# A change to a kernel

A Trainium2 kernel in raw Bass for eight cores. Each change is traced through the code before it is run; then its result is given, and at the end why.

## The inputs

The reference program's inputs, by name, type and shape, before any split over the cores:

~~~text
x: float32 [8, 256, 1024]
itok_B_0_23: int32 [8]
itok_B_2_6: int32 [8]
itok_B_4_50: int32 [8]
itok_B_3_7: int32 [8]
L0_cond_W: float32 [1024, 1024]
L0_cond_b: float32 [1024]
L0_cond_lora_As: float32 [32, 1024, 16]
L0_cond_lora_Bs: float32 [32, 16, 1024]
L1_cond_W_gate: float32 [2752, 1024]
L1_cond_W_up: float32 [2752, 1024]
L1_cond_W_down: float32 [1024, 2752]
L1_cond_A_gate: float32 [1, 16, 16, 1024]
L1_cond_B_gate: float32 [1, 16, 2752, 16]
L1_cond_A_up: float32 [1, 16, 16, 1024]
L1_cond_B_up: float32 [1, 16, 2752, 16]
L1_cond_A_down: float32 [1, 16, 16, 2752]
L1_cond_B_down: float32 [1, 16, 1024, 16]
L2_cond_A: float32 [64, 1024, 16]
L2_cond_B: float32 [64, 16, 1024]
L3_cond_A: float32 [8, 1024, 16]
L3_cond_B: float32 [8, 16, 1024]
~~~

## The kernel

This version passes the check below.

~~~python
from contextlib import ExitStack
import numpy as np
import concourse.bass as bass
from concourse import mybir
ALU = mybir.AluOpType
ACT = mybir.ActivationFunctionType
F32 = mybir.dt.float32
F32R = mybir.dt.float32r
I32 = mybir.dt.int32
CORES = 8
P = 128
TB, H, F, RANK = 256, 1024, 2752, 16
KH = H // P
FULL = F // P
TAIL = F - FULL * P
NF = FULL + 1
GRP = 4 * RANK
N_L0, N_L1, N_L2, N_L3 = 32, 16, 64, 8
SCALE0, SCALE1 = 2.0, 0.5
assert 2 * TAIL == P and 2 * GRP == P
BLK = KH
UNIT = BLK * P
U_GU = KH
U_TAIL = U_GU + 2 * FULL
U_DT = U_TAIL + 1
U_DN = U_DT + 1
N_UNITS = U_DN + KH * FULL // BLK
assert KH * FULL % BLK == 0 and U_TAIL % 2 == 0
N_LOADS = (N_UNITS + 1) // 2
EARLY = 3
RAWS = 3
RING = 4
G_A0, G_B0, G_AGU, G_BGU, G_AD, G_UA2, G_V, G_BD, G_UR, G_S23, N_GATHERS = range(11)
BGU_PARTS = 4
BGU_COLS = F // BGU_PARTS
assert F % BGU_PARTS == 0
F_A0, F_B0, F_AGU, F_AD, F_A2V, F_BD, F_UR, F_UV, F_S23 = 1, 2, 3, 5, 8, 10, 11, 12, 13
F_BGU = [4, 6, 7, 9]
X_PARTS = [(0, 1), (1, 3), (3, 5), (5, 8)]
W_PARTS = [(0, 0, 2), (0, 2, 4), (0, 4, 6), (0, 6, 8), (1, 0, 4), (1, 4, 8), (2, 0, 8), (3, 0, 8)]
OUT_DVE = [(0, 1), (1, 2), (2, 4)]
OUT_ACT = [(4, 5), (5, 6), (6, 8)]
OUT_ORDER = [0, 4, 1, 5, 2, 3, 6, 7]
assert W_PARTS[-1][0] + 1 <= RING
T_0, T_GU, T_D, T_UV = range(1, 5)
def split_count(u):
    if u <= W_PARTS[-1][0]:
        return sum(w <= u for w, _, _ in W_PARTS)
    return len(W_PARTS) + u - W_PARTS[-1][0]
def part_of(parts, k):
    return [k < b for _, b in parts].index(True)
def ring_index(u):
    return u if u < U_DT else u - 1
def group_count(f, up):
    return KH + 2 * f + (2 if up and f < FULL else 1)
def down_count(m):
    return KH + 2 * FULL + 1 + m + 1
def down_unit(m):
    return U_DN + ((FIRST_TAIL_AT if m == 0 else (m + 1) * FULL - 1) // BLK)
FIRST_TAIL_AT = FULL + 8
TAIL_HI_AT = {1: 19, 2: 9, 3: 10, 4: 9, 5: 10, 6: 9}
FOLD_AT = 9
FOLD_A_AT = 15
N_ZEROED = 8
FIRST_ADD = 2
WARM_UP = 14
WIDE = range(KH - 1)
HIDDEN_LAG = 2
def bgu_part(f):
    return min(((f + 1) * P - 1) // BGU_COLS, BGU_PARTS - 1)
def adapted_layers(nc, x, bias_mask, ids_rule, weights, last_weights, a0, b0, agu, bgu, ad, ua2, v, bd, ur, s23,
                   out):
    with ExitStack() as ctx:
        def sb(name, shape, dt):
            return ctx.enter_context(nc.sbuf_tensor(name, shape, dt))
        def sem(name):
            return ctx.enter_context(nc.semaphore(name))
        x_both = sb("x_both", [P, KH, 2, TB], F32R)
        x1_both = sb("x1_both", [P, KH, 2, TB], F32R)
        act_both = sb("act_both", [P, FULL, 2, TB], F32R)
        xhi, x1hi, acthi = (t[:, :, 0, :] for t in (x_both, x1_both, act_both))
        xlo, x1lo, actlo = (t[:, :, 1, :] for t in (x_both, x1_both, act_both))
        tail_act = sb("tail_act", [P, TB], F32R)
        tail_rows = sb("tail_rows", [P, TB], F32R)
        whi = sb("whi", [P, RING, UNIT], F32R)
        wlo = sb("wlo", [P, RING, UNIT], F32R)
        dt_hi = sb("dt_hi", [P, UNIT], F32R)
        dt_lo = sb("dt_lo", [P, UNIT], F32R)
        raw = sb("raw", [P, RAWS, 2 * UNIT], F32)
        res = sb("res", [P, KH, TB], F32)
        a0_raw = sb("a0_raw", [P, KH * RANK], F32)
        agu_raw = sb("agu_raw", [P, KH * 2 * RANK], F32)
        ad_raw = sb("ad_raw", [P, NF * RANK], F32)
        ua2_raw = sb("ua2_raw", [P, 2 * KH * RANK], F32)
        v_raw = sb("v_raw", [P, KH * RANK], F32)
        b_raw = sb("b_raw", [P, H], F32)
        bgu_raw = sb("bgu_raw", [P, F], F32)
        a_first = sb("a_first", [P, KH, P], F32R)
        agu_f = sb("agu_f", [P, KH, P], F32R)
        ad_f = sb("ad_f", [P, NF, P], F32R)
        b_first = sb("b_first", [P, H], F32R)
        bgu_f = sb("bgu_f", [P, NF * P], F32R)
        fold_low = sb("fold_low", [P, RANK], F32)
        fold_sum = sb("fold_sum", [GRP, RANK], F32)
        fold_hi = sb("fold_hi", [GRP, RANK], F32R)
        fold_rows = sb("fold_rows", [P, RANK], F32R)
        r0 = sb("r0", [P, TB], F32R)
        r_gate = sb("r_gate", [P, TB], F32R)
        r_up = sb("r_up", [P, TB], F32R)
        r_gu = sb("r_gu", [P, TB], F32R)
        r_uv = sb("r_uv", [P, TB], F32R)
        rows_sum = sb("rows_sum", [P, TB], F32)
        rows_hi = sb("rows_hi", [P, TB], F32R)
        gate_act = sb("gate_act", [P, 2, TB], F32)
        hidden = sb("hidden", [P, 2, TB], F32)
        bias_mask_sb = sb("bias_mask_sb", [P, KH + 2], F32)
        bias_sb, mask_sb = bias_mask_sb[:, 0:KH], bias_mask_sb[:, KH:KH + 2]
        warm = sb("warm", [P, 1], F32)
        warm_w = sb("warm_w", [P, P], F32R)
        unit_matrix = sb("unit_matrix", [P, P], F32R)
        warm_x = sb("warm_x", [P, TB], F32R)
        ids_rule_sb = sb("ids_rule_sb", [P, 3, N_GATHERS], I32)
        row_of = sb("row_of", [P, N_GATHERS], I32)
        bgu_rows = sb("bgu_rows", [P, BGU_PARTS], I32)
        bgu_rule = sb("bgu_rule", [P, 2, BGU_PARTS], I32)
        acc = [ctx.enter_context(nc.psum_tensor(f"acc{i}", [P, 2 * TB], F32)) for i in range(4)]
        proj = [ctx.enter_context(nc.psum_tensor(f"proj{i}", [P, 2 * TB], F32)) for i in range(4)]
        out_bank = {0: acc[0], 4: acc[1], 1: acc[2], 5: acc[3], 2: proj[1], 6: proj[2]}
        t0, tgu, td = proj[0], proj[1], proj[2]
        tuv = proj[0][:, 0:TB]
        fold_low_ps, fold_ps = proj[3][0:GRP - RANK, RANK:2 * RANK], proj[3][0:GRP, 0:RANK]
        fold_a_ps = proj[1][:, 0:KH * RANK]
        ids_in = sem("ids_in")
        bias_mask_in = sem("bias_mask_in")
        x_in = [sem(f"x_in{k}") for k in range(len(X_PARTS))]
        first_in = [sem(f"first_in{n}") for n in range(len(W_PARTS) + 2)]
        raw_in = [sem(f"raw_in{s}") for s in range(RAWS)]
        scaled_ids = sem("scaled_ids")
        bgu_ruled = sem("bgu_ruled")
        rows_known = sem("rows_known")
        gathered_bgu = [sem(f"gathered_bgu{n}") for n in range(BGU_PARTS)]
        gathered = [sem(f"gathered{g}") for g in range(N_GATHERS)]
        factor_hi = sem("factor_hi")
        factor_done = sem("factor_done")
        zeroed = sem("zeroed")
        warm_set = sem("warm_set")
        warm_zeroed = sem("warm_zeroed")
        hi_done = sem("hi_done")
        split_done = sem("split_done")
        unit_used = sem("unit_used")
        x_hi = sem("x_hi")
        x_split = sem("x_split")
        x1_part = sem("x1_part")
        x1_done = sem("x1_done")
        x1_hi = sem("x1_hi")
        x1_split = sem("x1_split")
        x2_part = sem("x2_part")
        x2_done = sem("x2_done")
        x2_hi = sem("x2_hi")
        x2_split = sem("x2_split")
        t_full = sem("t_full")
        t_low = sem("t_low")
        t_whole = sem("t_whole")
        t_rounded = sem("t_rounded")
        rows_ready = sem("rows_ready")
        group_done = sem("group_done")
        gate_low = sem("gate_low")
        gate_whole = sem("gate_whole")
        up_low = sem("up_low")
        up_whole = sem("up_whole")
        silu_done = sem("silu_done")
        prod_done = sem("prod_done")
        act_hi = sem("act_hi")
        act_split = sem("act_split")
        fold_full = sem("fold_full")
        fold_copied = sem("fold_copied")
        fold_added = sem("fold_added")
        fold_rounded = sem("fold_rounded")
        fold_ready = sem("fold_ready")
        v_folded = sem("v_folded")
        x4_sum = sem("x4_sum")
        x4_done = sem("x4_done")
        x4_copied = sem("x4_copied")
        unit_made = sem("unit_made")
        out_done = sem("out_done")
        block = ctx.enter_context(nc.Block())
        def copies(factor, g):
            return factor[:, :, g:g + 3 * RANK].rearrange("p k (g r) -> p k g r", g=3)
        def by_tile(t):
            return t.rearrange("p (k r) -> p k r", r=RANK)
        def agu_src(part):
            return by_tile(agu_raw[:, part * KH * RANK:(part + 1) * KH * RANK])
        u_src, a2_src = (by_tile(ua2_raw[:, n * KH * RANK:(n + 1) * KH * RANK]) for n in range(2))
        def bgu_cuts(n):
            lo, hi = n * BGU_COLS, (n + 1) * BGU_COLS
            full = min(hi, FULL * P)
            cuts = [(slice(0, P), bgu_f[:, lo:full], bgu_raw[:, lo:full])]
            if hi > full:
                cuts.append((slice(0, GRP), bgu_f[0:GRP, full:hi], bgu_raw[0:GRP, full:hi]))
                cuts.append((slice(GRP, P), bgu_f[GRP:P, full + TAIL:hi + TAIL], bgu_raw[GRP:P, full:hi]))
            return cuts
        def raw_unit(u):
            return raw[:, (u // 2) % RAWS, (u % 2) * UNIT:(u % 2 + 1) * UNIT]
        @block.sync
        def _(sp):
            def load_x(n):
                k = slice(*X_PARTS[n])
                sp.dma_start(res[:, k, :], x[:, k, :]).then_inc(x_in[n], 16)
            for n, (u, a, b) in enumerate(W_PARTS):
                c = slice(a * P, b * P)
                sp.dma_start(raw_unit(u)[:, c], weights[u // 2][:, u % 2 * UNIT + a * P:u % 2 * UNIT + b * P]
                             ).then_inc(first_in[n], 16)
                if n == 0:
                    load_x(0)
                if n + 1 < len(X_PARTS):
                    load_x(n + 1)
            sp.wait_ge(x_split, len(X_PARTS))
            for u in range(2 * EARLY - 2, 2 * EARLY):
                sp.dma_start(raw_unit(u), weights[u // 2][:, u % 2 * UNIT:(u % 2 + 1) * UNIT]
                             ).then_inc(first_in[len(W_PARTS) + u % 2], 16)
            for q in range(EARLY, N_LOADS):
                s = q % RAWS
                if q >= RAWS:
                    sp.wait_ge(split_done, split_count(2 * (q - RAWS) + 1))
                if 2 * q + 1 < N_UNITS:
                    sp.dma_start(raw[:, s, :], weights[q]).then_inc(raw_in[s], 16)
                else:
                    sp.dma_start(raw[:, s, 0:UNIT], last_weights).then_inc(raw_in[s], 16)
            def store(a, b):
                sp.dma_start(out[:, a:b, :], res[:, a:b, :]).then_inc(out_done, 16)
            sp.wait_ge(x4_done, 2)
            store(0, 2)
            sp.wait_ge(x4_copied, 2)
            store(4, 6)
            sp.wait_ge(x4_done, 3)
            store(2, 4)
            sp.wait_ge(out_done, 16 * 4)
        @block.gpsimd
        def _(pool):
            def gather(g, dst, table):
                rows = dst.shape[0]
                pool.indirect_dma_start(
                    out=dst, out_offset=None, in_=table,
                    in_offset=bass.IndirectOffsetOnAxis(ap=row_of[0:rows, g:g + 1], axis=0)).then_inc(gathered[g], 16)
            def gather_bgu(n):
                pool.indirect_dma_start(
                    out=bgu_raw[:, n * BGU_COLS:(n + 1) * BGU_COLS], out_offset=None,
                    in_=bgu.rearrange("r (n c) -> (r n) c", n=BGU_PARTS),
                    in_offset=bass.IndirectOffsetOnAxis(ap=bgu_rows[:, n:n + 1], axis=0)
                    ).then_inc(gathered_bgu[n], 16)
            pool.dma_start(ids_rule_sb[:], ids_rule).then_inc(ids_in, 16)
            pool.dma_start(bias_mask_sb[:], bias_mask).then_inc(bias_mask_in, 16)
            nc.gpsimd.memset(bgu_rule[:, 0, :], BGU_PARTS).then_inc(bgu_ruled, 1)
            for n in range(BGU_PARTS):
                nc.gpsimd.memset(bgu_rule[:, 1, n:n + 1], n).then_inc(bgu_ruled, 1)
            for t in (a_first[:, :, GRP:P], b_first[:], r_gate[:], r_up[:], bgu_f[:, FULL * P:NF * P], fold_rows[:],
                      fold_low[:], ad_f[:, :, 0:GRP]):
                nc.gpsimd.memset(t.bitcast(F32), 0.0).then_inc(zeroed, 1)
            pool.wait_ge(warm_zeroed, 1)
            nc.gpsimd.affine_select(unit_matrix[:], warm_w[:].bitcast(F32), [[-1, P]], ALU.not_equal,
                                    1.0, base=0, channel_multiplier=1).then_inc(unit_made, 1)
            pool.wait_ge(rows_known, 1)
            gather(G_A0, a0_raw[:], a0)
            gather(G_B0, b_raw[0:GRP], b0)
            gather(G_AGU, agu_raw[:], agu)
            pool.wait_ge(split_done, split_count(4))
            pool.wait_ge(rows_known, 2)
            gather_bgu(0)
            pool.wait_ge(x1_split, 2)
            gather(G_AD, ad_raw[:], ad)
            pool.wait_ge(act_split, 1)
            gather_bgu(1)
            gather(G_BD, b_raw[:], bd)
            pool.wait_ge(act_split, 3)
            gather_bgu(2)
            gather(G_UA2, ua2_raw[:], ua2)
            gather(G_V, v_raw[:], v)
            pool.wait_ge(act_split, 6)
            gather_bgu(3)
            pool.wait_ge(factor_done, F_BGU[-1])
            gather(G_UR, bgu_raw[:, H:2 * H], ur)
            gather(G_S23, bgu_raw[:, 0:H], s23)
        @block.scalar
        def _(act):
            def rounded(dst, src, scale=1.0):
                return nc.scalar.activation(dst, src, ACT.Copy, scale=scale)
            def a_hi(dst, src, scale=1.0):
                n = src.shape[1]
                return rounded(dst, src.unsqueeze(2).to_broadcast([P, n, 3, RANK]), scale)
            def a0_hi():
                act.wait_ge(gathered[G_A0], 16)
                a_hi(copies(a_first, 0), by_tile(a0_raw[:]), SCALE0).then_inc(factor_hi, 1)
            def b0_hi():
                act.wait_ge(zeroed, N_ZEROED)
                act.wait_ge(gathered[G_B0], 16)
                rounded(b_first[0:GRP], b_raw[0:GRP]).then_inc(factor_hi, 1)
            def agu_hi():
                act.wait_ge(gathered[G_AGU], 16)
                a_hi(copies(agu_f, 0), agu_src(0), SCALE1)
                a_hi(copies(agu_f, GRP), agu_src(1), SCALE1).then_inc(factor_hi, 1)
            def bgu_hi(n):
                act.wait_ge(gathered_bgu[n], 16)
                for _, dst, src in bgu_cuts(n):
                    ins = rounded(dst, src)
                ins.then_inc(factor_hi, 1)
            def ad_hi():
                act.wait_ge(gathered[G_AD], 16)
                a_hi(copies(ad_f, GRP), by_tile(ad_raw[:]), SCALE1).then_inc(factor_hi, 1)
            def a2v_hi():
                act.wait_ge(gathered[G_UA2], 16)
                act.wait_ge(gathered[G_V], 16)
                act.wait_ge(t_full, T_0)
                a_hi(copies(a_first, 0), a2_src)
                a_hi(copies(a_first, GRP), by_tile(v_raw[:])).then_inc(factor_hi, 1)
            def fold_parts():
                act.wait_ge(fold_full, 1)
                nc.scalar.activation(fold_low[0:GRP - RANK], fold_low_ps, ACT.Copy).then_inc(fold_copied, 1)
                act.wait_ge(fold_added, 1)
                rounded(fold_hi[:], fold_sum[:]).then_inc(fold_rounded, 1)
            def ur_hi():
                act.wait_ge(gathered[G_UR], 16)
                act.wait_ge(group_done, KH)
                rounded(b_first[:], bgu_raw[:, H:2 * H]).then_inc(factor_hi, 1)
            def uv_hi():
                act.wait_ge(v_folded, 1)
                a_hi(copies(a_first, 0), u_src)
                a_hi(copies(a_first, GRP), by_tile(v_raw[:])).then_inc(factor_hi, 1)
            def bd_hi():
                act.wait_ge(gathered[G_BD], 16)
                rounded(dt_lo[GRP:P], b_raw[GRP:P]).then_inc(factor_hi, 1)
            def s23_hi():
                act.wait_ge(gathered[G_S23], 16)
                act.wait_ge(fold_full, 2)
                rounded(b_first[:], bgu_raw[:, 0:H]).then_inc(factor_hi, 1)
            between = {0: ad_hi, 2: lambda: bgu_hi(1), 6: lambda: bgu_hi(2), 7: a2v_hi, 10: fold_parts,
                       11: lambda: bgu_hi(3), 12: bd_hi, 13: ur_hi, 16: uv_hi, 17: s23_hi}
            def unit_hi(u):
                if u >= N_UNITS:
                    return
                s, q = (u // 2) % RAWS, u // 2
                if q < EARLY:
                    act.wait_ge(first_in[len(W_PARTS) + u % 2], 16)
                else:
                    act.wait_ge(raw_in[s], 16 * (q // RAWS))
                if u == U_DT:
                    dst = dt_hi[:]
                else:
                    r = ring_index(u)
                    if r >= RING:
                        act.wait_ge(unit_used, r - RING + 1)
                    dst = whi[:, r % RING, :]
                rounded(dst, raw_unit(u)).then_inc(hi_done, 1)
            def first_hi(n):
                u, a, b = W_PARTS[n]
                c = slice(a * P, b * P)
                act.wait_ge(first_in[n], 16)
                rounded(whi[:, u, c], raw_unit(u)[:, c]).then_inc(hi_done, 1)
            def round_rows(t, n, rows=slice(0, P)):
                act.wait_ge(t_full, n)
                if n > T_0:
                    act.wait_ge(rows_ready, n - 1)
                if n < T_UV:
                    nc.scalar.activation(rows_sum[rows], t[rows, TB:2 * TB], ACT.Copy).then_inc(t_low, 1)
                    act.wait_ge(t_whole, n)
                    t = rows_sum
                rounded(rows_hi[rows], t[rows]).then_inc(t_rounded, 1)
            def x1_round(m):
                act.wait_ge(x1_done, m + 1)
                rounded(x1hi[:, m, :], res[:, m, :]).then_inc(x1_hi, 1)
            def x2_round(m):
                act.wait_ge(x2_done, m + 1)
                rounded(xhi[:, m, :], res[:, m, :]).then_inc(x2_hi, 1)
            def gate_low_terms(f):
                act.wait_ge(group_done, group_count(f, False))
                if f >= 2:
                    act.wait_ge(prod_done, f - 1)
                nc.scalar.activation(gate_act[:, f % 2, :], acc[2 * (f % 2)][:, TB:2 * TB], ACT.Copy
                                     ).then_inc(gate_low, 1)
            def up_low_terms(f):
                act.wait_ge(group_done, group_count(f, True))
                if f >= 2:
                    act.wait_ge(act_split, f - 1)
                nc.scalar.activation(hidden[:, f % 2, :], acc[2 * (f % 2) + 1][:, TB:2 * TB], ACT.Copy
                                     ).then_inc(up_low, 1)
            def silu(f):
                if f < FULL:
                    act.wait_ge(gate_whole, f + 1)
                    gate = gate_act[:, f % 2, :]
                    nc.scalar.activation(gate, gate, ACT.Silu).then_inc(silu_done, 1)
                else:
                    act.wait_ge(group_done, group_count(f, False))
                    act.wait_ge(prod_done, f - 1)
                    nc.scalar.activation(gate_act[0:TAIL, f % 2, :], acc[2 * (f % 2)][0:TAIL, 0:TB], ACT.Silu
                                         ).then_inc(silu_done, 1)
            def hidden_hi(f):
                act.wait_ge(prod_done, f + 1)
                if f < FULL:
                    rounded(acthi[:, f, :], hidden[:, f % 2, :]).then_inc(act_hi, 1)
                else:
                    rounded(tail_act[0:TAIL, :], hidden[0:TAIL, f % 2, :]).then_inc(act_hi, 1)
                    rounded(tail_rows[0:TAIL, :], hidden[0:TAIL, f % 2, :]).then_inc(act_hi, 1)
            act.wait_ge(warm_set, 1)
            nc.scalar.activation(warm[:], warm[:], ACT.Silu)
            def first_x_hi(n):
                k = slice(*X_PARTS[n])
                act.wait_ge(x_in[n], 16)
                rounded(xhi[:, k, :], res[:, k, :]).then_inc(x_hi, 1)
            for n in range(len(W_PARTS)):
                first_hi(n)
                if n == 0:
                    first_x_hi(0)
                if n + 1 < len(X_PARTS):
                    first_x_hi(n + 1)
                if W_PARTS[n][0] == 2:
                    a0_hi()
            b0_hi()
            round_rows(t0, T_0)
            for m in range(KH):
                if m < KH - 1:
                    unit_hi(m + RING)
                if m == 3:
                    agu_hi()
                x1_round(m)
            unit_hi(KH - 1 + RING)
            bgu_hi(0)
            round_rows(tgu, T_GU)
            for f in range(FULL):
                if f == 0:
                    unit_hi(KH + RING)
                gate_low_terms(f)
                if f:
                    unit_hi(KH + RING + 2 * f)
                silu(f)
                up_low_terms(f)
                unit_hi(KH + RING + 2 * f + 1)
                hidden_hi(f)
                if f in between:
                    between[f]()
            unit_hi(U_DN + 2)
            silu(FULL)
            unit_hi(U_DN + 3)
            hidden_hi(FULL)
            unit_hi(U_DN + 4)
            unit_hi(U_DN + 5)
            round_rows(td, T_D, slice(GRP, P))
            m = 0
            for u in range(U_DN + 6, N_UNITS + RING):
                while m < KH and down_unit(m) + RING == u:
                    x2_round(m)
                    m += 1
                unit_hi(u)
            round_rows(tuv, T_UV)
            for n, (a, b) in enumerate(OUT_ACT):
                act.wait_ge(x4_sum, OUT_ORDER.index(b - 1) + 1)
                nc.scalar.activation(res[:, a:b, :].rearrange("p k n -> p (k n)"), out_bank[a][:, 0:(b - a) * TB],
                                     ACT.Copy).then_inc(x4_copied, 1)
            a, b = OUT_ACT[-1]
            act.wait_ge(x4_copied, len(OUT_ACT))
            act.dma_start(out[:, a:b, :], res[:, a:b, :]).then_inc(out_done, 16)
        @block.vector
        def _(dve):
            def low(dst, src, hi):
                return nc.vector.tensor_tensor(dst, src, hi.bitcast(F32), ALU.subtract)
            def a_lo(dst, src, scale=1.0):
                return nc.vector.scalar_tensor_tensor(dst[:, :, 3 * RANK:GRP], src, scale,
                                                      dst[:, :, 0:RANK].bitcast(F32), ALU.mult, ALU.subtract)
            def b_lo(rows, dst, src):
                return nc.vector.scalar_tensor_tensor(dst, dst.bitcast(F32), mask_sb[rows, 1:2], src, ALU.mult, ALU.add)
            def a0_lo():
                dve.wait_ge(factor_hi, F_A0)
                a_lo(a_first[:, :, 0:GRP], by_tile(a0_raw[:]), SCALE0).then_inc(factor_done, 1)
            def b0_lo():
                dve.wait_ge(factor_hi, F_B0)
                b_lo(slice(0, GRP), b_first[0:GRP], b_raw[0:GRP]).then_inc(factor_done, 1)
            def agu_lo():
                dve.wait_ge(factor_hi, F_AGU)
                a_lo(agu_f[:, :, 0:GRP], agu_src(0), SCALE1)
                a_lo(agu_f[:, :, GRP:P], agu_src(1), SCALE1).then_inc(factor_done, 1)
            def bgu_lo(n):
                dve.wait_ge(factor_hi, F_BGU[n])
                for cut in bgu_cuts(n):
                    ins = b_lo(*cut)
                ins.then_inc(factor_done, 1)
            def ad_lo():
                dve.wait_ge(factor_hi, F_AD)
                a_lo(ad_f[:, :, GRP:P], by_tile(ad_raw[:]), SCALE1).then_inc(factor_done, 1)
            def a2v_lo():
                dve.wait_ge(factor_hi, F_A2V)
                a_lo(a_first[:, :, 0:GRP], a2_src)
                a_lo(a_first[:, :, GRP:P], by_tile(v_raw[:])).then_inc(factor_done, 1)
            def fold_parts():
                dve.wait_ge(fold_copied, 1)
                nc.vector.tensor_tensor(fold_sum[:], fold_ps, fold_low[0:GRP], ALU.add).then_inc(fold_added, 1)
                dve.wait_ge(fold_rounded, 1)
                nc.vector.scalar_tensor_tensor(fold_rows[0:GRP], fold_hi[:].bitcast(F32), mask_sb[0:GRP, 0:1],
                                               fold_sum[:], ALU.mult, ALU.add).then_inc(fold_ready, 1)
            def ur_lo():
                dve.wait_ge(factor_hi, F_UR)
                b_lo(slice(0, P), b_first[:], bgu_raw[:, H:2 * H]).then_inc(factor_done, 1)
            def uv_lo():
                dve.wait_ge(fold_full, 2)
                nc.vector.tensor_tensor(v_raw[:], fold_a_ps, v_raw[:], ALU.add).then_inc(v_folded, 1)
                dve.wait_ge(factor_hi, F_UV)
                a_lo(a_first[:, :, 0:GRP], u_src)
                a_lo(a_first[:, :, GRP:P], by_tile(v_raw[:])).then_inc(factor_done, 1)
            def bd_lo():
                dve.wait_ge(factor_hi, F_BD)
                b_lo(slice(GRP, P), dt_lo[GRP:P], b_raw[GRP:P]).then_inc(factor_done, 1)
            def s23_lo():
                dve.wait_ge(factor_hi, F_S23)
                b_lo(slice(0, P), b_first[:], bgu_raw[:, 0:H]).then_inc(factor_done, 1)
            between = {0: ad_lo, 2: lambda: bgu_lo(1), 6: lambda: bgu_lo(2), 7: a2v_lo, 10: fold_parts,
                       11: lambda: bgu_lo(3), 12: bd_lo, 13: ur_lo, 16: uv_lo, 17: s23_lo}
            def unit_lo(u):
                if u >= N_UNITS:
                    return
                dve.wait_ge(hi_done, split_count(u))
                if u == U_DT:
                    ins = low(dt_lo[0:TAIL], raw_unit(u)[0:TAIL], dt_hi[0:TAIL])
                else:
                    r = ring_index(u) % RING
                    ins = low(wlo[:, r, :], raw_unit(u), whi[:, r, :])
                ins.then_inc(split_done, 1)
            def first_lo(n):
                u, a, b = W_PARTS[n]
                c = slice(a * P, b * P)
                dve.wait_ge(hi_done, n + 1)
                low(wlo[:, u, c], raw_unit(u)[:, c], whi[:, u, c]).then_inc(split_done, 1)
            def sum_rows(t, n, rows=slice(0, P)):
                dve.wait_ge(t_low, n)
                nc.vector.tensor_tensor(rows_sum[rows], t[rows, 0:TB], rows_sum[rows], ALU.add).then_inc(t_whole, 1)
            def rows_of(dst, t, rows=slice(0, P)):
                return nc.vector.scalar_tensor_tensor(dst[rows], rows_hi[rows].bitcast(F32), mask_sb[rows, 0:1],
                                                      t[rows], ALU.mult, ALU.add)
            def x1(m):
                dve.wait_ge(group_done, m + 1)
                done = x1_part if m in WIDE else x1_done
                nc.vector.scalar_tensor_tensor(res[:, m, :], acc[m % 4][:, 0:TB], bias_sb[:, m:m + 1], res[:, m, :],
                                               ALU.add, ALU.add).then_inc(done, 1)
                if m in WIDE:
                    dve.wait_ge(x1_part, m + 1)
                    nc.vector.tensor_tensor(res[:, m, :], acc[m % 4][:, TB:2 * TB], res[:, m, :], ALU.add
                                            ).then_inc(x1_done, 1)
            def x1_low(m):
                dve.wait_ge(x1_hi, m + 1)
                low(x1lo[:, m, :], res[:, m, :], x1hi[:, m, :]).then_inc(x1_split, 1)
            def x2(m):
                dve.wait_ge(group_done, down_count(m))
                done = x2_part if m in WIDE else x2_done
                nc.vector.tensor_tensor(res[:, m, :], acc[m % 4][:, 0:TB], res[:, m, :], ALU.add).then_inc(done, 1)
                if m in WIDE:
                    dve.wait_ge(x2_part, m + 1)
                    nc.vector.tensor_tensor(res[:, m, :], acc[m % 4][:, TB:2 * TB], res[:, m, :], ALU.add
                                            ).then_inc(x2_done, 1)
            def x2_low(m):
                dve.wait_ge(x2_hi, m + 1)
                low(xlo[:, m, :], res[:, m, :], xhi[:, m, :]).then_inc(x2_split, 1)
            def add_high(f, up):
                dve.wait_ge(up_low if up else gate_low, f + 1)
                dst = (hidden if up else gate_act)[:, f % 2, :]
                nc.vector.tensor_tensor(dst, acc[2 * (f % 2) + up][:, 0:TB], dst, ALU.add
                                        ).then_inc(up_whole if up else gate_whole, 1)
            def product(f):
                dve.wait_ge(silu_done, f + 1)
                if f < FULL:
                    dve.wait_ge(up_whole, f + 1)
                    nc.vector.tensor_tensor(hidden[:, f % 2, :], gate_act[:, f % 2, :], hidden[:, f % 2, :],
                                            ALU.mult).then_inc(prod_done, 1)
                else:
                    dve.wait_ge(act_hi, f - 1)
                    nc.vector.tensor_tensor(hidden[0:TAIL, f % 2, :], gate_act[0:TAIL, f % 2, :],
                                            acc[2 * (f % 2)][TAIL:P, 0:TB], ALU.mult).then_inc(prod_done, 1)
            def hidden_lo(f):
                dve.wait_ge(act_hi, f + 1)
                if f < FULL:
                    low(actlo[:, f, :], hidden[:, f % 2, :], acthi[:, f, :]).then_inc(act_split, 1)
                else:
                    low(tail_act[TAIL:P, :], hidden[0:TAIL, f % 2, :], tail_act[0:TAIL, :]).then_inc(act_split, 1)
            nc.vector.memset(warm[:], 0.0).then_inc(warm_set, 1)
            for t in (warm_w, warm_x):
                nc.vector.memset(t[:].bitcast(F32), 0.0).then_inc(warm_zeroed, 1)
            def first_x_lo(n):
                k = slice(*X_PARTS[n])
                dve.wait_ge(x_hi, n + 1)
                low(xlo[:, k, :], res[:, k, :], xhi[:, k, :]).then_inc(x_split, 1)
            def find_rows():
                dve.wait_ge(ids_in, 16)
                nc.vector.tensor_tensor(row_of[:], ids_rule_sb[:, 0, :], ids_rule_sb[:, 1, :], ALU.mult
                                        ).then_inc(scaled_ids, 1)
                dve.wait_ge(scaled_ids, 1)
                nc.vector.tensor_tensor(row_of[:], row_of[:], ids_rule_sb[:, 2, :], ALU.add).then_inc(rows_known, 1)
                dve.wait_ge(rows_known, 1)
                dve.wait_ge(bgu_ruled, 1 + BGU_PARTS)
                nc.vector.tensor_tensor(bgu_rows[:], row_of[:, G_BGU:G_BGU + 1].to_broadcast([P, BGU_PARTS]),
                                        bgu_rule[:, 0, :], ALU.mult).then_inc(scaled_ids, 1)
                dve.wait_ge(scaled_ids, 2)
                nc.vector.tensor_tensor(bgu_rows[:], bgu_rows[:], bgu_rule[:, 1, :], ALU.add).then_inc(rows_known, 1)
            for n in range(len(W_PARTS)):
                first_lo(n)
                if n == 0:
                    first_x_lo(0)
                    find_rows()
                if n + 1 < len(X_PARTS):
                    first_x_lo(n + 1)
                if W_PARTS[n][0] == 2:
                    a0_lo()
            dve.wait_ge(bias_mask_in, 16)
            dve.wait_ge(zeroed, N_ZEROED)
            b0_lo()
            sum_rows(t0, T_0)
            dve.wait_ge(t_rounded, T_0)
            rows_of(r0, rows_sum).then_inc(rows_ready, 1)
            for m in range(KH):
                x1(m)
                if m < KH - 1:
                    unit_lo(m + RING)
                if m == 3:
                    agu_lo()
                x1_low(m)
            unit_lo(KH - 1 + RING)
            bgu_lo(0)
            sum_rows(tgu, T_GU)
            dve.wait_ge(t_rounded, T_GU)
            rows_of(r_gate, rows_sum, slice(0, GRP))
            rows_of(r_up, rows_sum, slice(GRP, P))
            rows_of(r_gu, rows_sum).then_inc(rows_ready, 1)
            for f in range(FULL):
                if f == 0:
                    unit_lo(KH + RING)
                add_high(f, False)
                if f:
                    unit_lo(KH + RING + 2 * f)
                add_high(f, True)
                product(f)
                unit_lo(KH + RING + 2 * f + 1)
                hidden_lo(f)
                if f in between:
                    between[f]()
            unit_lo(U_DN + 2)
            product(FULL)
            unit_lo(U_DN + 3)
            hidden_lo(FULL)
            unit_lo(U_DN + 4)
            unit_lo(U_DN + 5)
            sum_rows(td, T_D, slice(GRP, P))
            dve.wait_ge(t_rounded, T_D)
            rows_of(tail_rows, rows_sum, slice(GRP, P)).then_inc(rows_ready, 1)
            m = 0
            for u in range(U_DN + 6, N_UNITS + RING):
                while m < KH and down_unit(m) + RING == u:
                    x2(m)
                    x2_low(m)
                    m += 1
                unit_lo(u)
            dve.wait_ge(t_rounded, T_UV)
            rows_of(r_uv, tuv).then_inc(rows_ready, 1)
            for a, b in OUT_DVE:
                dve.wait_ge(x4_sum, OUT_ORDER.index(b - 1) + 1)
                y = res[:, a:b, :].rearrange("p k n -> p (k n)")
                nc.vector.tensor_tensor(y, out_bank[a][:, 0:(b - a) * TB], y, ALU.add).then_inc(x4_done, 1)
        @block.tensor
        def _(pe):
            def mm(dst, stationary, moving, start=False, stop=False):
                return pe.matmul(dst, stationary, moving, start=start, stop=stop)
            def unit_ready(u):
                pe.wait_ge(split_done, split_count(u))
            def thrice(dst, u, j, hi, lo, start):
                r, c = ring_index(u) % RING, slice(j * P, (j + 1) * P)
                mm(dst, whi[:, r, c], hi, start)
                mm(dst, whi[:, r, c], lo)
                ins = mm(dst, wlo[:, r, c], hi)
                if j == BLK - 1:
                    ins.then_inc(unit_used, 1)
            def wide(dst, u, j, both, start):
                r, c = ring_index(u) % RING, slice(j * P, (j + 1) * P)
                mm(dst, whi[:, r, c], both.rearrange("p s n -> p (s n)"), start)
                ins = mm(dst[:, 0:TB], wlo[:, r, c], both[:, 0, :])
                if j == BLK - 1:
                    ins.then_inc(unit_used, 1)
            def project(t, factor, both, start, stop):
                return mm(t[:], factor, both.rearrange("p s n -> p (s n)"), start, stop)
            def bank(g):
                return acc[g % 4][:, 0:TB]
            def tile(m):
                return slice(m * P, (m + 1) * P)
            def add_b0(m):
                mm(bank(m), b_first[:, tile(m)], r0[:], stop=True).then_inc(group_done, 1)
            pe.wait_ge(warm_zeroed, 2)
            for _ in range(WARM_UP):
                mm(tgu[:, 0:TB], warm_w[:], warm_x[:], True, True)
            for m in range(KH):
                if m >= 4:
                    pe.wait_ge(x1_done, m - 3)
                if m >= RING:
                    unit_ready(m)
                for k in range(KH):
                    if m < RING:
                        pe.wait_ge(split_done, sum((u, a) <= (m, k) for u, a, _ in W_PARTS))
                    if m == 0:
                        pe.wait_ge(x_split, part_of(X_PARTS, k) + 1)
                    if m in WIDE:
                        wide(acc[m % 4][:], m, k, x_both[:, k], k == 0)
                    else:
                        thrice(bank(m), m, k, xhi[:, k, :], xlo[:, k, :], k == 0)
                if m == 1:
                    pe.wait_ge(factor_done, F_A0)
                    pe.wait_ge(zeroed, N_ZEROED)
                    for k in range(KH):
                        ins = project(t0, a_first[:, k, :], x_both[:, k], k == 0, k == KH - 1)
                    ins.then_inc(t_full, 1)
                if m == FIRST_ADD:
                    pe.wait_ge(factor_done, F_B0)
                    pe.wait_ge(rows_ready, T_0)
                    for late in range(FIRST_ADD):
                        add_b0(late)
                if m >= FIRST_ADD:
                    add_b0(m)
            def gu_block(f, up, k):
                g = 2 * f + up
                if f < FULL:
                    wide(acc[g % 4][:], U_GU + g, k, x1_both[:, k], k == 0)
                else:
                    thrice(bank(g), U_GU + g, k, x1hi[:, k, :], x1lo[:, k, :], k == 0)
            def add_gu(f, up):
                pe.wait_ge(factor_done, F_BGU[bgu_part(f)])
                rows = r_gu if f == FULL else r_up if up else r_gate
                mm(bank(2 * f + up), bgu_f[:, tile(f)], rows[:], stop=True).then_inc(group_done, 1)
            def project_gu(k):
                return project(tgu, agu_f[:, k, :], x1_both[:, k], k == 0, k == KH - 1)
            def project_hidden(f):
                pe.wait_ge(act_split, f + 1)
                if f < FULL:
                    project(td, ad_f[:, f, :], act_both[:, f], f == 0, False)
                else:
                    mm(td[:, 0:TB], ad_f[:, f, :], tail_act[:], stop=True).then_inc(t_full, 1)
            pe.wait_ge(factor_done, F_AGU)
            for k in range(KH):
                pe.wait_ge(x1_split, k + 1)
                ins = project_gu(k)
                if k == KH - 1:
                    ins.then_inc(t_full, 1)
                for up in range(2):
                    if k == 0:
                        unit_ready(U_GU + up)
                    gu_block(0, up, k)
            for f in range(1, NF):
                for up in range(2 if f < FULL else 1):
                    if f >= 2:
                        pe.wait_ge(up_whole if up else gate_whole, f - 1)
                    unit_ready(U_GU + 2 * f + up)
                    for k in range(KH):
                        gu_block(f, up, k)
                    if f == 1 and not up:
                        pe.wait_ge(rows_ready, T_GU)
                        add_gu(0, 0)
                        add_gu(0, 1)
                    add_gu(f, up)
                    if f >= HIDDEN_LAG and not up:
                        if f == HIDDEN_LAG:
                            pe.wait_ge(factor_done, F_AD)
                        project_hidden(f - HIDDEN_LAG)
                if f == FOLD_AT:
                    pe.wait_ge(factor_done, F_A2V)
                    for k in range(KH):
                        ins = mm(proj[3][:, 0:2 * RANK], a_first[:, k, :], a_first[:, k, P - 2 * RANK:P], k == 0,
                                 k == KH - 1)
                    ins.then_inc(fold_full, 1)
                if f == FOLD_A_AT:
                    pe.wait_ge(factor_done, F_UR)
                    pe.wait_ge(fold_ready, 1)
                    for k in range(KH):
                        ins = mm(fold_a_ps[:, k * RANK:(k + 1) * RANK], b_first[:, tile(k)], fold_rows[:], True, True)
                    ins.then_inc(fold_full, 1)
            def add_tail_hi(m):
                mm(bank(m), dt_hi[:, tile(m)], tail_act[:])
            def add_tail_lo(m):
                if m == 0:
                    pe.wait_ge(rows_ready, T_D)
                    pe.wait_ge(factor_done, F_BD)
                mm(bank(m), dt_lo[:, tile(m)], tail_rows[:], stop=True).then_inc(group_done, 1)
            def project_uv(m):
                pe.wait_ge(x2_split, m + 1)
                mm(tuv, a_first[:, m, :], xhi[:, m, :], m == 0)
                return mm(tuv, a_first[:, m, :], xlo[:, m, :], False, m == KH - 1)
            bank_read = [(gate_whole, NF - 1), (up_whole, NF - 1), (prod_done, NF), (up_whole, NF - 2)]
            for m in range(KH):
                if m < 4:
                    pe.wait_ge(*bank_read[m])
                else:
                    pe.wait_ge(x2_done, m - 3)
                for f in range(FULL):
                    i = m * FULL + f
                    u, j = U_DN + i // BLK, i % BLK
                    if j == 0:
                        unit_ready(u)
                    if m == 0 and f >= NF - HIDDEN_LAG:
                        pe.wait_ge(act_split, f + 1)
                    if m in WIDE:
                        wide(acc[m % 4][:], u, j, act_both[:, f], f == 0)
                    else:
                        thrice(bank(m), u, j, acthi[:, f, :], actlo[:, f, :], f == 0)
                    if i == FULL // 2:
                        project_hidden(FULL - 1)
                    if i == FULL - 3:
                        project_hidden(FULL)
                    if i == FIRST_TAIL_AT:
                        add_tail_hi(0)
                        add_tail_lo(0)
                    if f == TAIL_HI_AT.get(m):
                        add_tail_hi(m)
                if m:
                    if m not in TAIL_HI_AT:
                        add_tail_hi(m)
                    add_tail_lo(m)
            pe.wait_ge(factor_done, F_UV)
            for m in range(KH):
                ins = project_uv(m)
            ins.then_inc(t_full, 1)
            def x4_bank(m):
                first = m if m in out_bank else m - 1
                return out_bank[first][:, (m - first) * TB:(m - first + 1) * TB]
            pe.wait_ge(unit_made, 1)
            for a, b in OUT_ACT:
                whole = out_bank[a][:, 0:(b - a) * TB].rearrange("p (k n) -> p k n", n=TB)
                mm(whole, unit_matrix[:], xhi[:, a:b, :], True)
                mm(whole, unit_matrix[:], xlo[:, a:b, :])
            pe.wait_ge(factor_done, F_S23)
            pe.wait_ge(rows_ready, T_UV)
            for m in OUT_ORDER:
                mm(x4_bank(m), b_first[:, tile(m)], r_uv[:], m < OUT_ACT[0][0], m != OUT_ACT[-1][0]).then_inc(x4_sum, 1)
def kernel(**inputs):
    import concourse.bacc as bacc
    from concourse.bass_utils import run_bass_kernel_spmd
    a = {k: np.ascontiguousarray(v) for k, v in inputs.items()}
    def tiles(w):
        k, m = w.shape
        return w.reshape(k // P, P, m // P, P).transpose(2, 1, 0, 3).reshape(m // P, P, k)
    def factor(w):
        n, k, r = w.shape
        return w.reshape(n, k // P, P, r).transpose(0, 2, 1, 3).reshape(n * P, k // P * r)
    def rows(w):
        return w.reshape(-1, w.shape[-1])
    gate, up, down = a["L1_cond_W_gate"].T, a["L1_cond_W_up"].T, a["L1_cond_W_down"].T
    cut = FULL * P
    gu = np.stack([tiles(gate[:, :cut]), tiles(up[:, :cut])], axis=1).reshape(2 * FULL, P, UNIT)
    shared = tiles(np.concatenate([gate[:, cut:], up[:, cut:]], axis=1))
    down_tail = np.concatenate([down[cut:], down[cut:]])[None]
    down_full = tiles(down[:cut]).reshape(KH, P, FULL, P).transpose(0, 2, 1, 3).reshape(-1, BLK, P, P)
    down_full = down_full.transpose(0, 2, 1, 3).reshape(-1, P, UNIT)
    units = np.concatenate([tiles(a["L0_cond_W"].T), gu, shared, down_tail, down_full])
    pairs = N_UNITS // 2
    weights = units[:2 * pairs].reshape(pairs, 2, P, UNIT).transpose(0, 2, 1, 3).reshape(pairs, P, 2 * UNIT)
    adt = a["L1_cond_A_down"][0].transpose(0, 2, 1)
    shared_inputs = {
        "weights": weights,
        "last_weights": units[-1],
        "a0": factor(a["L0_cond_lora_As"]),
        "b0": rows(a["L0_cond_lora_Bs"]),
        "agu": np.concatenate([factor(a["L1_cond_A_gate"][0].transpose(0, 2, 1)),
                               factor(a["L1_cond_A_up"][0].transpose(0, 2, 1))], axis=1),
        "bgu": np.concatenate([rows(a["L1_cond_B_gate"][0].transpose(0, 2, 1)),
                               rows(a["L1_cond_B_up"][0].transpose(0, 2, 1))]),
        "ad": factor(np.concatenate([adt, adt[:, cut:]], axis=1)),
        "ua2": np.concatenate([factor(a["L2_cond_B"].transpose(0, 2, 1)), factor(a["L2_cond_A"])], axis=1),
        "v": factor(a["L3_cond_B"].transpose(0, 2, 1)),
        "bd": rows(a["L1_cond_B_down"][0].transpose(0, 2, 1)),
        "ur": rows(a["L2_cond_B"]),
        "s23": np.concatenate([rows(a["L2_cond_A"].transpose(0, 2, 1)), rows(a["L3_cond_A"].transpose(0, 2, 1))]),
    }
    part = np.arange(P)
    copy = part % GRP // RANK
    mask = np.stack([np.where(copy == 1, -1.0, 0.0), np.where(copy == 2, -1.0, 0.0)], axis=1).astype(np.float32)
    upper = part >= GRP
    rule = np.zeros((P, 2, N_GATHERS), np.int32)
    for g in range(N_GATHERS):
        by_rank = g in (G_B0, G_BGU, G_BD, G_UR, G_S23)
        rule[:, 0, g] = RANK if by_rank else P
        rule[:, 1, g] = part % RANK if by_rank else part
    rule[upper, 1, G_BGU] += N_L1 * RANK
    rule[upper, 1, G_S23] += N_L2 * RANK
    shared_inputs["bias_mask"] = np.concatenate([a["L0_cond_b"].reshape(KH, P).T, mask], axis=1)
    e0, e1, e2, e3 = (a[n] for n in ("itok_B_0_23", "itok_B_2_6", "itok_B_4_50", "itok_B_3_7"))
    maps = []
    for c in range(CORES):
        ids = np.zeros((P, N_GATHERS), np.int32)
        for g, e in ((G_A0, e0), (G_B0, e0), (G_AGU, e1), (G_BGU, e1), (G_AD, e1), (G_UA2, e2), (G_V, e3), (G_BD, e1),
                     (G_UR, e2)):
            ids[:, g] = e[c]
        ids[:, G_S23] = np.where(upper, e3[c], e2[c])
        maps.append({"x": a["x"][c].reshape(TB, KH, P).transpose(2, 1, 0),
                     "ids_rule": np.concatenate([ids[:, None], rule], axis=1), **shared_inputs})
    maps = [{f"in_{n}": np.ascontiguousarray(v) for n, v in m.items()} for m in maps]
    nc = bacc.Bacc("TRN2", target_bir_lowering=False, num_devices=CORES, dynamic_dma_scratch_size=4096)
    names = ("x", "bias_mask", "ids_rule", "weights", "last_weights", "a0", "b0", "agu", "bgu", "ad", "ua2",
             "v", "bd", "ur", "s23")
    args = []
    for name in names:
        v = maps[0][f"in_{name}"]
        args.append(nc.dram_tensor(f"in_{name}", v.shape, mybir.dt.from_np(v.dtype), kind="ExternalInput").ap())
    out = nc.dram_tensor("out_y", (P, KH, TB), F32, kind="ExternalOutput").ap()
    adapted_layers(nc, *args, out)
    got = run_bass_kernel_spmd(nc, maps, core_ids=list(range(CORES))).results
    return np.stack([got[c]["out_y"].transpose(2, 1, 0).reshape(TB, H) for c in range(CORES)])
~~~

## The check

Each version is built for the chip and then run in the instruction-level simulator with its race detector on. The run must end, and the outputs must be finite and agree with the reference within bounds. A version can fail by a data race, a semaphore race, a deadlock, NaN or inf, wrong values, a read of memory that it has not written, or a refusal by the build. The simulator fills memory that was never written with NaN and refuses most reads of bytes that still belong to an earlier tile.

## Change 1, to the kernel above

~~~diff
--- before.py
+++ after.py
@@ -63,7 +63,8 @@
 FOLD_A_AT = 15
 N_ZEROED = 8
 FIRST_ADD = 2
-WARM_UP = 14
+WARM_UP = 18
+WARM_BASE, WARM_STEP = 99, 365
 WIDE = range(KH - 1)
 HIDDEN_LAG = 2
 def bgu_part(f):
@@ -144,7 +145,7 @@
         factor_done = sem("factor_done")
         zeroed = sem("zeroed")
         warm_set = sem("warm_set")
-        warm_zeroed = sem("warm_zeroed")
+        warm_made = sem("warm_made")
         hi_done = sem("hi_done")
         split_done = sem("split_done")
         unit_used = sem("unit_used")
@@ -228,13 +229,14 @@
                     sp.dma_start(raw[:, s, 0:UNIT], last_weights).then_inc(raw_in[s], 16)
             def store(a, b):
                 sp.dma_start(out[:, a:b, :], res[:, a:b, :]).then_inc(out_done, 16)
-            sp.wait_ge(x4_done, 2)
-            store(0, 2)
-            sp.wait_ge(x4_copied, 2)
-            store(4, 6)
+            for n in range(2):
+                sp.wait_ge(x4_done, n + 1)
+                store(*OUT_DVE[n])
+                sp.wait_ge(x4_copied, n + 1)
+                store(*OUT_ACT[n])
             sp.wait_ge(x4_done, 3)
-            store(2, 4)
-            sp.wait_ge(out_done, 16 * 4)
+            store(*OUT_DVE[2])
+            sp.wait_ge(out_done, 16 * 6)
         @block.gpsimd
         def _(pool):
             def gather(g, dst, table):
@@ -248,6 +250,9 @@
                     in_=bgu.rearrange("r (n c) -> (r n) c", n=BGU_PARTS),
                     in_offset=bass.IndirectOffsetOnAxis(ap=bgu_rows[:, n:n + 1], axis=0)
                     ).then_inc(gathered_bgu[n], 16)
+            for t in (warm_w, warm_x):
+                nc.gpsimd.iota(t[:], [[-WARM_STEP, t.shape[1]]], base=WARM_BASE, channel_multiplier=WARM_STEP,
+                               allow_small_or_imprecise_dtypes=True).then_inc(warm_made, 1)
             pool.dma_start(ids_rule_sb[:], ids_rule).then_inc(ids_in, 16)
             pool.dma_start(bias_mask_sb[:], bias_mask).then_inc(bias_mask_in, 16)
             nc.gpsimd.memset(bgu_rule[:, 0, :], BGU_PARTS).then_inc(bgu_ruled, 1)
@@ -256,8 +261,8 @@
             for t in (a_first[:, :, GRP:P], b_first[:], r_gate[:], r_up[:], bgu_f[:, FULL * P:NF * P], fold_rows[:],
                       fold_low[:], ad_f[:, :, 0:GRP]):
                 nc.gpsimd.memset(t.bitcast(F32), 0.0).then_inc(zeroed, 1)
-            pool.wait_ge(warm_zeroed, 1)
-            nc.gpsimd.affine_select(unit_matrix[:], warm_w[:].bitcast(F32), [[-1, P]], ALU.not_equal,
+            pool.wait_ge(zeroed, 3)
+            nc.gpsimd.affine_select(unit_matrix[:], r_gate[:, 0:P].bitcast(F32), [[-1, P]], ALU.not_equal,
                                     1.0, base=0, channel_multiplier=1).then_inc(unit_made, 1)
             pool.wait_ge(rows_known, 1)
             gather(G_A0, a0_raw[:], a0)
@@ -577,8 +582,6 @@
                 else:
                     low(tail_act[TAIL:P, :], hidden[0:TAIL, f % 2, :], tail_act[0:TAIL, :]).then_inc(act_split, 1)
             nc.vector.memset(warm[:], 0.0).then_inc(warm_set, 1)
-            for t in (warm_w, warm_x):
-                nc.vector.memset(t[:].bitcast(F32), 0.0).then_inc(warm_zeroed, 1)
             def first_x_lo(n):
                 k = slice(*X_PARTS[n])
                 dve.wait_ge(x_hi, n + 1)
@@ -685,7 +688,7 @@
                 return slice(m * P, (m + 1) * P)
             def add_b0(m):
                 mm(bank(m), b_first[:, tile(m)], r0[:], stop=True).then_inc(group_done, 1)
-            pe.wait_ge(warm_zeroed, 2)
+            pe.wait_ge(warm_made, 2)
             for _ in range(WARM_UP):
                 mm(tgu[:, 0:TB], warm_w[:], warm_x[:], True, True)
             for m in range(KH):
~~~

### Trace

1. Hunks in order.
   - WARM_UP goes from 14 to 18, and WARM_BASE = 99 and WARM_STEP = 365 are added.
   - Semaphore `warm_zeroed` becomes `warm_made`.
   - SP stores `out` in six pieces instead of four (five on SP, one on ACT). Semaphores: `x4_done`, `x4_copied`, `out_done`.
   - Pool writes `warm_w` and `warm_x` by iota, ahead of its first DMAs.
   - Pool's `affine_select` reads `r_gate[:, 0:P]` after `zeroed >= 3`, instead of `warm_w` after `warm_zeroed >= 1`.
   - The two DVE memsets of the warm tiles are removed.
   - PE waits for `warm_made >= 2`.

2. Renamed semaphore. The old waits stood on Pool and PE, and the old increments on DVE. The Pool wait is replaced, the PE wait renamed, and both DVE increments removed. `warm_made` receives 1 + 1 from two iotas and has one waiter, at 2. No use of `warm_zeroed` is left in the printed lines.

3. Who writes the warm tiles before PE reads them? `nc.gpsimd.iota(t[:], [[-WARM_STEP, t.shape[1]]], ..., channel_multiplier=WARM_STEP, ...)` runs for `warm_w` [128, 128] and `warm_x` [128, 256]. The pattern counts 128 and then 256 fill each row, and all 128 partitions are covered. PE waits for both, so no byte stays unwritten. Both outputs are in SBUF, which Pool may write, and the Trainium skill's GPSIMD page names iota as Pool work.

4. Are the iota values and dtype safe? Element (p, j) is 99 + 365p - 365j. For `warm_w` the extremes are 99 + 365·127 = 46454 and 99 - 46355 = -46256. For `warm_x` the lowest is 99 - 365·255 = -92976. These lie far below 2^24, so float32 holds them. The tile dtype is F32R, and the call passes `allow_small_or_imprecise_dtypes=True`. Pool's `affine_select` already writes `unit_matrix[:]` as F32R, so that output dtype on this engine is accepted in the passing kernel. A product sum is at most 128·46454·92976, about 5.5e11, which is finite.

5. Can the nonzero warm results reach an answer? They land in `tgu[:, 0:TB]`, which is the first half of `proj[1]`. Each warm matmul has start and stop set. The next use of the bank is `project_gu(0)` with start = True over all 512 columns, so old values are overwritten. Subsequent columns k = 1..7 add to that. `sum_rows` and `round_rows` wait for `t_full`, which comes after k = 7. The later uses of `proj[1]`, `fold_a_ps` and `out_bank[2]`, also begin with start. The 18 warm writes are on one engine, whose matmuls complete in program order. No engine reads the bank between them.

6. Does iota stall anything by a cycle? The iotas carry no wait and stand first on Pool. The ids DMA follows, then memsets, then `affine_select`, then `rows_known`. PE's wait needs only the iotas. No circular wait arises.

7. `affine_select` source. The memset order is `a_first`, `b_first`, `r_gate`, so the third increment belongs to `r_gate`. All eight increments of `zeroed` are on Pool, which is a FIFO, so 3 means the `r_gate` clear is complete. `r_gate` is [128, 256], and the slice 0:128 matches `unit_matrix`. With base 0, step -1 and multiplier 1, p - j is zero on the diagonal. Elsewhere the source's 0 is kept, and 1.0 is filled on the diagonal. The identity is therefore unchanged.

8. Unlike `warm_w`, `r_gate` is rewritten: DVE does `rows_of(r_gate, rows_sum, slice(0, GRP))`. Can that write meet the read? No DVE wait names `unit_made`; only PE waits for it, near the end. DVE's `zeroed >= 8` covers the memsets, which precede the `affine_select`, so it does not cover the read.

9. Another chain is needed. Pool issues `gather(G_AGU, ...)` after the `affine_select`. ACT's `agu_hi` waits for `gathered[G_AGU]`, DVE's `agu_lo` waits for `factor_hi`, PE waits for `factor_done >= F_AGU` before `project_gu`, and `t_full` leads through `t_low`, `t_whole` and `t_rounded` to DVE's write. So the write follows completion of a DMA that Pool issued later than the read.

10. Does that DMA's issue imply the read is over? The GPSIMD page warns that consecutive Pool instructions are no barrier between Q7 cores, though each core serves its own instructions in order. The DMA page puts descriptor generation on a pair of cores, so the other six could in principle still be in `affine_select`. However, gather A0 and then B0 precede AGU, and `gather_bgu(0)` comes later behind waits. If issue order on the Pool queue counts as FIFO for this instruction, the chain orders the read before the write. If the DMA is treated as detached from earlier Pool work, nothing does. The passing kernel's `act.wait_ge(x4_copied, len(OUT_ACT))` before a DMA guards data that the DMA itself reads through the HWDGE, which is a different case. This place stays the weakest in the change. In time the gap is wide: a 128-column select against a whole layer of matmuls.

11. Output stores. For n = 0: `x4_done >= 1` stores tile 0, written by DVE's first add on (0, 1); `x4_copied >= 1` stores tile 4, from ACT's (4, 5). For n = 1: 2 and 2 store tiles 1 and 5. Then `x4_done >= 3` stores (2, 4). ACT itself stores (6, 8) after `x4_copied >= 3`. The pieces cover 0..7 once each. Increments: 5·16 + 16 = 96, and SP waits for `16 * 6` = 96. One wait for the full total leaves no intermediate value to be misread, and both `x4` counters have a single producing engine.

12. Removed DVE memsets: the neighbours are `memset(warm)` and the weight splits. The next DVE wait is on `hi_done`, and no wait went with the removed lines. `warm` itself still gets its memset and `warm_set`.

13. Weighing. The warm tiles, the PSUM restart, the identity and the store counts all close. The riskiest new access is Pool's read of `r_gate` against DVE's later write. It is ordered, if at all, through the later-issued `gather(G_AGU, ...)` on Pool's in-order queue and the chain to `t_rounded`. The forecast is a pass, with a data race on `r_gate` as the main alternative.

Verdict before the run: it passes the check (chance of passing: 66 in 100).

### Result

The version failed with a data race.

~~~text
RaceCondition: Single-core race (core 0)
WRITE(r_gate) without proper synchronization with prior op READ(r_gate) which is Pool instruction #23, but this WRITE is only synchronized with Pool instructions through #22.
Prior Instruction I-166 :  PL TensorScalarAffineSelect out=[dt.float32r@unit_matrix_set:[[128, 128], [1, 128]]] in=[R[Pool_val_1065353216_167], dt.float32@r_gate_set:[[256, 128], [1, 128]]] base=0 pattern=[[-1, 128]] channel_multiplier=1 compare_op=AluOpType.not_equal fill_value=nan  update:S[unit_made]++1
Current Instruction I-875 : DVE TensorScalarPtr wait:S[t_rounded]>=2 out=[dt.float32r@r_gate_set:[[256, 64], [1, 256]]] in=[dt.float32@rows_hi_set:[[256, 64], [1, 256]], dt.float32@bias_mask_sb_set+8:[[10, 64], [1, 1]], dt.float32@rows_sum_set:[[256, 64], [1, 256]]] op0=AluOpType.mult reverse0=False op1=AluOpType.add reverse1=False apply_transpose=False is_tensor_scalar_addr=False is_scalar_tensor_tensor=True is_tensor_tensor_scan=False negate_second_output=False 
~~~

## Trying a fix

Step 10 left this open: Pool instruction #23 is the `affine_select` reading `r_gate[:, 0:P]`, and DVE's `rows_of(r_gate, ...)`, waiting on `t_rounded` at 2, is ordered only through #22. DVE must wait for `unit_made`, the read's own completion increment, before writing.

~~~diff
--- before.py
+++ after.py
@@ -625,4 +625,5 @@
             sum_rows(tgu, T_GU)
             dve.wait_ge(t_rounded, T_GU)
+            dve.wait_ge(unit_made, 1)
             rows_of(r_gate, rows_sum, slice(0, GRP))
             rows_of(r_up, rows_sum, slice(GRP, P))
~~~

The wait puts DVE's write after the completed read of `r_gate`. `unit_made` reaches 1 once, with PE as its other waiter, so no count changes. The `affine_select` waits only for three Pool memsets, so no cycle forms. The remaining risk is a fault hidden behind this one, mainly in the six stores; their pieces are disjoint and their increments total 96. A pass is strongly expected. Chance of passing: 94 in 100.

The patched version passed the check.

The run confirms that a DVE wait on `unit_made` removes the race and that the check finds no second fault behind it; the patched version was not run on a chip. The patch cures the fault and keeps every part of change 1. It gives up only DVE's freedom to reach this write before the select completes. A Pool wait on `unit_made` before `gather(G_AGU, ...)` would close the chain of step 9 too, but would hold that gather and the Pool work behind it until the select completes. That form was not run.

## Why change 1 failed

The rule that decides the case: a completed DMA does not prove completion of an earlier compute instruction on the same queue unless the issuing engine waited for that completion, or drained, before it issued the DMA. The Trainium skill's GPSIMD page states that completion gates what waits on the instruction's semaphore, and that a Q7 core starts the next Pool instruction without waiting for the others. The message fits the rule: the completed gather does not count the select, #23, as finished. Before the change the select read `warm_w`, which had no writer after its memset.

On a chip the write comes a whole layer later, so harm is unclear; not run.

The trace in hindsight. Step 8 found the pair and that DVE does not wait for `unit_made`. Step 10 then raised a doubt, that six cores "could in principle still be in `affine_select`", but left it on an "if": "If issue order on the Pool queue counts as FIFO for this instruction, the chain orders the read before the write." Step 13 took that branch.

Assumed unchecked: that a completed DMA proves completion of an earlier compute instruction on the same queue. Nothing in the printed code supported it: `gathered[g]` is incremented by the DMA, and only `unit_made` is incremented by the select. In the failing version its only waiter was PE, after the write.

The wide time gap in step 10 is no order either. The deciding counts of steps 4, 5 and 11 hold: the iota extremes, the restart of `proj[1]`, and 80 + 16 = 96 on `out_done`. The patched version passed with all three parts in place.

To carry over. When a Pool compute instruction's source is moved to a buffer that another engine rewrites later, check that the rewriter waits, directly or through a chain, on an increment that proves that instruction complete, such as its own, that of a later Pool compute instruction, which needs all eight cores, or that of an explicit Pool drain. A later DMA from the Pool queue does not stand in for it unless Pool waits for that completion, or explicitly drains, before it issues the DMA.
